# A change to a kernel

A Trainium2 kernel in raw Bass. Each change is traced through the code before it is run; then its result is given, and at the end why.

## The inputs

The reference program's inputs, by name, type and shape:

~~~text
x: float32 [4, 512, 512]
ctx_2048: float32 [4, 64, 512]
mask_BxS2_ik0: int32 [4, 64]
mask_BxS2_bf1: bool [4, 64]
L0_xattn_ln1_scale: float32 [512]
L0_xattn_ln1_offset: float32 [512]
L0_xattn_wq1: float32 [512, 2048]
L0_xattn_bq1: float32 [2048]
L0_xattn_wk1: float32 [512, 2048]
L0_xattn_bk1: float32 [2048]
L0_xattn_wv1: float32 [512, 2048]
L0_xattn_bv1: float32 [2048]
L0_xattn_wo1: float32 [2048, 512]
L0_xattn_bo1: float32 [512]
L0_xattn_bias_k1: float32 [1, 1, 16, 128]
L0_xattn_bias_v1: float32 [1, 1, 16, 128]
L0_xattn_ln2_scale: float32 [512]
L0_xattn_ln2_offset: float32 [512]
L0_xattn_wq2: float32 [512, 2048]
L0_xattn_bq2: float32 [2048]
L0_xattn_wk2: float32 [512, 2048]
L0_xattn_bk2: float32 [2048]
L0_xattn_wv2: float32 [512, 2048]
L0_xattn_bv2: float32 [2048]
L0_xattn_wo2: float32 [2048, 512]
L0_xattn_bo2: float32 [512]
L0_xattn_bias_k2: float32 [1, 1, 16, 128]
L0_xattn_bias_v2: float32 [1, 1, 16, 128]
L0_xattn_ln_mlp_scale: float32 [512]
L0_xattn_ln_mlp_offset: float32 [512]
L0_xattn_w_fc1: float32 [512, 2048]
L0_xattn_b_fc1: float32 [2048]
L0_xattn_w_fc2: float32 [2048, 512]
L0_xattn_b_fc2: float32 [512]
L1_xattn_w_q: float32 [512, 512]
L1_xattn_w_k: float32 [512, 512]
L1_xattn_w_v: float32 [512, 512]
L1_xattn_w_o: float32 [512, 512]
L1_xattn_alpha: float32 []
L2_xattn_q_w: float32 [512, 512]
L2_xattn_q_b: float32 [512]
L2_xattn_kv_w: float32 [512, 1024]
L2_xattn_kv_b: float32 [1024]
L2_xattn_out_w: float32 [512, 512]
L2_xattn_out_b: float32 [512]
L2_xattn_postnorm_w: float32 [512]
L2_xattn_mlp_w1: float32 [512, 2048]
L2_xattn_mlp_b1: float32 [2048]
L2_xattn_mlp_w2: float32 [2048, 512]
L2_xattn_mlp_b2: float32 [512]
L3_xattn_ln1_w: float32 [512]
L3_xattn_ln1_b: float32 [512]
L3_xattn_q_w: float32 [512, 512]
L3_xattn_q_b: float32 [512]
L3_xattn_k_w: float32 [512, 512]
L3_xattn_k_b: float32 [512]
L3_xattn_v_w: float32 [512, 512]
L3_xattn_v_b: float32 [512]
L3_xattn_cproj_w: float32 [512, 512]
L3_xattn_cproj_b: float32 [512]
L3_xattn_ln2_w: float32 [512]
L3_xattn_ln2_b: float32 [512]
L3_xattn_fc_w: float32 [512, 2048]
L3_xattn_fc_b: float32 [2048]
L3_xattn_proj_w: float32 [2048, 512]
L3_xattn_proj_b: float32 [512]
~~~

## The kernel

This version passes the check below. Parts that the changes do not touch are left out, as marked.

~~~python
from contextlib import ExitStack
import concourse.bass as bass
from concourse import mybir
F32 = mybir.dt.float32
F32R = mybir.dt.float32r
I32 = mybir.dt.int32
U8 = mybir.dt.uint8
ALU = mybir.AluOpType
ACT = mybir.ActivationFunctionType
AX = mybir.AxisListType
P = 128
B = 4
S = 512
C = 64
D = 512
KT = D // P
TOK = B * S
TILES = TOK // P
TPB = S // P
CTOK = B * C
F = 2048
FB = F // D
H = 16
HK0 = 128
HG = 4
HD = D // H
# ... lines 27 to 55 left out
class Net:
    def __init__(self, nc, ctx, dram):
        self.nc, self.ctx, self.dram, self.stage_sems = nc, ctx, dram, []
        self.x = self.sbuf("x", [P, TILES, D], F32)
        self.ctx_f = self.sbuf("ctx_f", [P, KT, CTOK], F32)
        self.ident = self.sbuf("ident", [P, P], F32)
        self.columns = self.sbuf("columns", [P, N_COLUMNS], F32)
    def sbuf(self, name, shape, dt, ctx=None):
        return (ctx or self.ctx).enter_context(self.nc.sbuf_tensor(name, shape, dt))
    def psum(self, name, shape, ctx):
        return ctx.enter_context(self.nc.psum_tensor(name, shape, F32))
    def sem(self, name):
        self.stage_sems.append(self.nc.alloc_semaphore(name=name))
        return self.stage_sems[-1]
# ... lines 70 to 103 left out
def l0_attentions(n):
    nc = n.nc
    K1 = C + 1
    W = HG * K1
    SCALE = float(HK0) ** -0.5
    GROUPS = L0_GROUPS
    ALL = len(L0_TAGS) * GROUPS
    KEY_TILE, VALUE_TILE, OUT_TILE, QUERY_TILE, BIAS_TILE, PREP = 0, 4, 8, 16, 32, 36
    LOW, AGAIN, ROW = HG, 2 * HG, 3 * HG
    USE = l0_turned_uses()
    with ExitStack() as mem:
        norm = n.sbuf("l0_norm", [P, KT, TOK], F32, mem)
        wk, wv, wq, wo = (n.sbuf(f"l0_{w}", [P, KT, D], F32, mem) for w in ("wk", "wv", "wqT", "wo"))
        keys = n.sbuf("l0_keys", [P, HG, B, K1], F32, mem)
        values = n.sbuf("l0_values", [P, HG, CTOK], F32, mem)
        key_map = n.sbuf("l0_key_map", [P, KT, B, HG, K1], F32, mem)
# ... lines 120 to 129 left out
        soft = n.sbuf("l0_soft", [P, 2, TPB, HG, K1], F32, mem)
        top, total, inverse = (n.sbuf(f"l0_{w}", [P, 2, TPB * HG], F32, mem) for w in ("top", "total", "inverse"))
        probs = n.sbuf("l0_probs", [P, 2, TPB, HG, C], F32, mem)
# ... lines 133 to 136 left out
        wide = n.psum("l0_wide", [P, TPB, 512], mem)
        turned = n.psum("l0_turned", [P, 2, S], mem)
        added = n.psum("l0_added", [P, 2, D], mem)
# ... lines 140 to 152 left out
        def row_at(b, j):
            here = slice(j % 2 * D, j % 2 * D + D)
# ... lines 155 to 165 left out
        def turned_uses(use):
            return USE[use] // 2 + 1
# ... lines 168 to 171 left out
        def _(sp):
            x = n.dram["x"].rearrange("(t p) d -> p t d", p=P)
            def load_x(b):
                here = slice(b * TPB, (b + 1) * TPB)
# ... lines 176 to 234 left out
        def _(pe):
# ... lines 236 to 261 left out
            def turned_bank(use):
                i = USE[use]
                if i >= 2:
                    pe.wait_ge(turned_out[i % 2], i // 2)
                return turned[:, i % 2, :]
# ... lines 267 to 340 left out
                    pe.wait_ge(s["out_added"], tile - 1)
# ... lines 342 to 407 left out
        def _(act):
# ... lines 409 to 411 left out
            def kind(G, name, count=1, h=0):
                at = COLUMNS[f"{tag_of(G)}_{name}"] + HG * (G % GROUPS) + h
                return n.columns[:, at:at + count]
            def take_keys(G, heads):
                for h in heads:
                    bank = prep_bank(G, KEY_TILE + h)
                    if h == 0:
                        act.copy(keys[:, :, :, C], kind(G, "bias_k", HG).unsqueeze(2).to_broadcast([P, HG, B]))
                    act.activation(keys[:, h, :, 0:C], bank[:, 0:CTOK].rearrange("p (b c) -> p b c", b=B), ACT.Identity,
                                   bias=kind(G, "bk", 1, h)).then_inc(prep_out[h % TPB], 1)
            def take_values(G, heads):
                for h in heads:
                    act.activation(values[:, h, :], prep_bank(G, VALUE_TILE + h)[:, 0:CTOK], ACT.Identity,
                                   bias=kind(G, "bv", 1, h)).then_inc(prep_out[h % TPB], 1)
# ... lines 426 to 431 left out
            def take_query(G, k, h):
                i = QUERY_TILE + HG * k + h
                act.copy(key_map[:, k, :, h, :], prep_bank(G, i)[:, 0:B * K1].rearrange("p (b c) -> p b c", b=B))\
                    .then_inc(prep_out[i % TPB], 1)
# ... lines 436 to 443 left out
            def take_norm(a, b, k):
                use = ("norm", a, b, k)
                act.wait_ge(s["turned_done"], USE[use] + 1)
                act.activation(norm[:, k, b * S:(b + 1) * S], turned[:, USE[use] % 2, :], ACT.Identity,
                               bias=n.col(f"{L0_TAGS[a]}_offset", k), scale=n.col(f"{L0_TAGS[a]}_scale", k))\
                    .then_inc(turned_out[USE[use] % 2], 1)
            def exps(G, b):
                act.wait_ge(s["shifted"], G * B + b + 1)
                act.activation(soft[:, b % 2, :, :, :], soft[:, b % 2, :, :, :], ACT.Exp, scale=SCALE).then_inc(s["exped"], 1)
# ... lines 453 to 506 left out
        def _(dve):
            links = [0]
            def link(instruction, wait=True):
                links[0] += 1
                instruction.then_inc(s["chain"], 1)
                if wait:
                    dve.wait_ge(s["chain"], links[0])
# ... lines 514 to 558 left out
            def shift(G, b, between=lambda step: None):
                i = G * B + b
                flat = soft[:, b % 2, :, :, :].rearrange("p t h c -> p t (h c)")
                add = query_bias[:, b, :, :].rearrange("p h c -> p (h c)").unsqueeze(1).to_broadcast([P, 2, W])
# ... lines 563 to 573 left out
                dve.tensor_reduce(top[:, b % 2, :], whole, AX.X, ALU.max).then_inc(s["chain"], 1)
# ... lines 575 to 579 left out
            def normalise(G, b):
# ... lines 581 to 591 left out
                here = learnt_all[:, b * TPB:(b + 1) * TPB, :, :]
                link(dve.tensor_tensor(here[:, :, :, g], whole[:, :, C].rearrange("p (t h) -> p t h", t=TPB),
                                       inverse[:, b % 2, :].rearrange("p (t h) -> p t h", t=TPB), ALU.mult), g == GROUPS - 1)
                if g == GROUPS - 1:
# ... lines 596 to 599 left out
                    mine = stack[:, :, :, :]
# ... lines 601 to 609 left out
            def add_outs(G, b, first, end):
                for j in range(first, end):
                    tile, t = TPB * (G * B + b) + j, b * TPB + j
                    dve.wait_ge(s["out_done"], tile + 1)
                    dve.tensor_tensor(n.x[:, t, :], added[:, t % 2, :], n.x[:, t, :], ALU.add).then_inc(s["out_added"], 1)
# ... lines 615 to 620 left out
            dve.tensor_copy(n.ctx_f[:, :, :], wide[:, :, 0:CTOK]).then_inc(s["ctx_ready"], 1)
            moments(0, 0)
            moments(0, 1)
            for G in range(ALL):
# ... lines 625 to 639 left out
                normalise(G, 0)
                if first:
                    dve.wait_ge(s["turned_done"], USE["norm", a, 2, KT - 1] + 1)
# ... lines 643 to 646 left out
                normalise(G, 1)
                add_outs(G, 0, 0, 2)
                split_probs(G, 1)
                shift(G, 2, lambda step: add_outs(G, 0, 2 + step, 3 + step))
                normalise(G, 2)
                add_outs(G, 1, 0, 2)
                split_probs(G, 2)
                shift(G, 3, lambda step: add_outs(G, 1, 2 + step, 3 + step))
                if last and G + 1 < ALL:
                    moments(a + 1, 0)
                add_outs(G, 2, 0, 2)
                normalise(G, 3)
                split_probs(G, 3)
                add_outs(G, 2, 2, TPB)
                if last and G + 1 < ALL:
                    moments(a + 1, 1)
# ... lines 663 to 708 stand in the diff
        @block.tensor
        def _(pe):
            def work_bank(use):
                i = WORK[use]
# ... lines 713 to 732 stand in the diff
                    out = work_bank((kind, m))
                    for k in range(KT):
                        last = pe.matmul(out[:, 0:CTOK], w[:, k, m * P:(m + 1) * P], source[:, k, :], start=k == 0, stop=k == KT - 1)
                    last.then_inc(s["work_done"], 1)
            def map_values(two):
                if two == 0:
                    pe.wait_ge(s["wo_loaded"], 16)
                    all_taken("value")
                out = work_bank(("value_map", two))
                for k in range(KT):
                    for e in range(2):
# ... lines 744 to 849 stand in the diff
            def link(instruction):
                links[0] += 1
                instruction.then_inc(s["chain"], 1)
# ... lines 853 to 899 stand in the diff
    KEYS = S + C
    CHUNKS = S // P + 1
    GROUPS = H // 4
    ALL = B * GROUPS
    TILES_OF = 4 * TPB
    RING = 3
    ROW, LAST = 96, 99
    INV = 1.0 / HD
    with ExitStack() as mem:
        wq, wk, wv, wo = weights
        bq_scaled = n.sbuf(f"{tag}_bq_scaled", [P, 16], F32, mem)
        bv_row, bo_row = n.sbuf(f"{tag}_bv_row", [P, D], F32, mem), n.sbuf(f"{tag}_bo_row", [P, D], F32, mem)
        keep = n.sbuf(f"{tag}_keep", [1, CTOK], I32, mem)
        mask = n.sbuf(f"{tag}_mask", [1, CTOK], F32R, mem)
# ... lines 914 to 920 left out
        values = n.sbuf(f"{tag}_values", [P, CHUNKS, D], F32, mem)
# ... lines 922 to 924 left out
        top = n.sbuf(f"{tag}_top", [P, TPB, 4], F32, mem)
        ctx_top = n.sbuf(f"{tag}_ctx_top", [P, TPB, 4], F32, mem)
        top_parts = n.sbuf(f"{tag}_top_parts", [P, TPB, 4, 32], F32, mem)
        inverse = n.sbuf(f"{tag}_inverse", [P, S], F32, mem)
        slot = n.psum(f"{tag}_slot", [P, 2, S], mem)
        ctx_slot = n.psum(f"{tag}_ctx_slot", [P, TPB, P], mem)
        slot_bank = (slot[:, 0, :], slot[:, 1, :], ctx_slot[:, :, :].rearrange("p t c -> p (t c)"))
        work = n.psum(f"{tag}_work", [P, 512], mem)
# ... lines 933 to 935 left out
        stack_loaded = [[n.sem(f"{tag}_stack{a}_{j}_loaded") for j in range(4)] for a in range(2)]
        mask_loaded = [n.sem(f"{tag}_mask{a}_loaded") for a in range(2)]
        s = {k: n.sem(f"{tag}_{k}") for k in (
# ... lines 939 to 966 left out
        def _(sp):
            def load_stack(g):
# ... lines 969 to 975 left out
                for j in range(4):
                    mine = slice(32 * j, 32 * j + 32)
# ... lines 978 to 1042 left out
        def _(pe):
# ... lines 1044 to 1121 left out
            def logits(g, i):
# ... lines 1123 to 1220 left out
        def _(act):
# ... lines 1222 to 1231 left out
            def take_q(g):
# ... lines 1233 to 1235 left out
                act.activation(projected[:, g % 2, 0, 0:S], bank_of(g, 0), ACT.Identity, bias=bq_scaled[:, g % GROUPS:g % GROUPS + 1],
                               scale=INV).then_inc(s["q_out"], 1)
# ... lines 1238 to 1251 left out
            def exps(g, c):
                if CHUNKS * g + c >= RING:
                    act.wait_ge(s["mix_done"], CHUNKS * g + c - RING + 1)
                if c == 3 or c == 4:
                    act.wait_ge(s["pair_summed"], 2 * g + 1)
                elif g:
                    act.wait_ge(s["pair_summed"], 2 * g)
                for j in range(4):
                    use = across_use(g, c, j)
                    act.wait_ge(s["across_done"], use + 1)
                    act.activation(weighed[0:height(c), (CHUNKS * g + c) % RING, j, :], across[0:height(c), use % 2, :], ACT.Exp)\
                        .then_inc(s["across_read"], 1)
                    if turns(g) and c == 0:
                        take_next(g, j)
# ... lines 1266 to 1283 left out
        def _(dve):
# ... lines 1285 to 1298 left out
            def take_values(b):
                for c in range(CHUNKS):
                    dve.wait_ge(s["values_done"], CHUNKS * b + c + 1)
                    dve.tensor_tensor(values[0:height(c), c, :], slot_bank[VALUE_BANK[c]][0:height(c), :], bv_row[0:height(c), :], ALU.add)\
                        .then_inc(s["values_out"], 1)
# ... lines 1304 to 1320 left out
            def invert(g, quarter):
                here = slice(quarter * P, (quarter + 1) * P)
# ... lines 1323 to 1325 left out
            def normalise(g):
                m, b = g % GROUPS, g // GROUPS
                dve.wait_ge(s["inverse_ready"], 4 * (g + 1))
                if b and m == 0:
                    dve.wait_ge(s["out_done"], TPB * b)
                dve.tensor_tensor(mixed[:, m, :], gathered[:, :], inverse[:, :], ALU.mult).then_inc(s["mixed_ready"], 1)
            def add_out(b):
                dve.wait_ge(s["rows_ready"], TPB * (b + 1))
                for t in range(TPB):
                    dve.wait_ge(s["out_done"], TPB * b + t + 1)
                    dve.tensor_tensor(rows[:, t, :], slot_bank[OUT_BANK[t]], rows[:, t, :], ALU.add).then_inc(s["out_added"], 1)
# ... lines 1337 to 1361 left out
def l3_uses():
    work, turned = [("key", m) for m in range(KT)], [("norm", 0, k) for k in range(KT)]
# ... lines 1364 to 1376 left out
    for half in range(2):
# ... lines 1378 to 1381 left out
def l3_attention(n):
    nc = n.nc
    SCALE = float(HD) ** -0.5
    GROUPS, PAIRS = H // 4, H // 2
    WORK, TURNED = l3_uses()
    with ExitStack() as mem:
# ... lines 1388 to 1391 left out
        keys = n.sbuf("l3_keys", [P, GROUPS, B, 4, C], F32, mem)
        values = n.sbuf("l3_values", [P, B, PAIRS, 2 * HD], F32, mem)
        probs = n.sbuf("l3_probs", [P, 2, TPB, H, C], F32, mem)
        probs_T = n.sbuf("l3_probs_T", [P, PAIRS, S], F32, mem)
# ... lines 1396 to 1400 left out
        top, total, inverse = (n.sbuf(f"l3_{w}", [P, 2, H], F32, mem) for w in ("top", "total", "inverse"))
# ... lines 1402 to 1404 left out
        work = n.psum("l3_work", [P, 2, 512], mem)
        score = n.psum("l3_score", [P, 2, H * C], mem)
        turned = n.psum("l3_turned", [P, 2, S], mem)
# ... lines 1408 to 1415 left out
        work_free = [n.sem(f"l3_work_free{i}") for i in range(2)]
        turned_free = [n.sem(f"l3_turned_free{i}") for i in range(2)]
        def work_uses(use):
            return WORK[use] // 2 + 1
        def turned_uses(use):
            return TURNED[use] // 2 + 1
# ... lines 1422 to 1439 left out
        def _(pool):
# ... lines 1441 to 1451 left out
            for b in range(B):
                pool.wait_ge(s["rows_ready"], b + 1)
                for t in range(TPB):
                    here = n.x[:, b * TPB + t, :]
                    pool.tensor_tensor(here, here, bo_row[:, :], ALU.add).then_inc(s["bias_added"], 1)
        @block.tensor
        def _(pe):
# ... lines 1459 to 1463 left out
            def turned_bank(use):
                i = TURNED[use]
                if i >= 2:
                    pe.wait_ge(turned_free[i % 2], i // 2)
                return turned[:, i % 2, :]
# ... lines 1469 to 1502 left out
            def logits(b, t):
# ... lines 1504 to 1518 left out
                    pe.wait_ge(s["probs_ready"], b * TPB + tiles_of(b, half)[-1] + 1)
# ... lines 1520 to 1567 left out
            for b in range(B):
                more = b + 1 < B
# ... lines 1570 to 1603 left out
        def _(act):
            def work_ready(use):
                act.wait_ge(s["work_done"], WORK[use] + 1)
                return work[:, WORK[use] % 2, :]
            def turned_ready(use):
                act.wait_ge(s["turned_done"], TURNED[use] + 1)
# ... lines 1610 to 1613 left out
            def take_norm(b, k):
                use = ("norm", b, k)
                if b and k == 0:
                    act.wait_ge(s["work_done"], WORK["query", b - 1, GROUPS - 1] + 1)
                bank = turned_ready(use)
                affine = {"scale": n.col("l3_scale", k), "bias": n.col("l3_offset", k)}
                act.activation(norm_hi[:, k, :], bank, ACT.Identity, **affine)
                act.activation(bank, bank, ACT.Identity, **affine).then_inc(s["scaled_ready"], 1)
            def take_query(b, m):
                use = ("query", b, m)
                act.activation(queries[:, b % 2, m, :], work_ready(use), ACT.Identity, bias=n.col("l3_bq", m))\
                    .then_inc(work_free[WORK[use] % 2], 1)
            def exps(b, t):
                act.wait_ge(s["shifted"], b * TPB + t + 1)
                act.activation(probs[:, b % 2, t, :, :], probs[:, b % 2, t, :, :], ACT.Exp, scale=SCALE).then_inc(s["exped"], 1)
            def take_turn(b, pair, half=0):
                use, tokens = ("turn", b, pair, half), tokens_of(b, half)
                act.copy(probs_T[:, pair, tokens], turned_ready(use)[:, tokens]).then_inc(turned_free[TURNED[use] % 2], 1)
            def take_mixed(b, m, half=0):
                tokens = tokens_of(b, half)
                act.copy(mixed_hi[:, m, tokens], work_ready(("mix", b, m, half))[:, tokens]).then_inc(s["mixed_high"], 1)
            roots(0)
            act.wait_ge(s["wq_loaded"], 16)
            for k in range(KT):
                act.copy(wq_hi[:, k, :], wq_raw[:, k, :]).then_inc(s["wq_high"], 1)
            for k in range(KT):
                take_norm(0, k)
            for m in range(GROUPS):
                take_query(0, m)
            for b in range(1, B):
                roots(b)
            for b in range(B):
                more = b + 1 < B
                if b:
                    for pair in range(4):
                        take_turn(b - 1, pair)
                    take_mixed(b - 1, 0)
                    take_turn(b - 1, 4)
                    take_turn(b - 1, 5)
                    take_mixed(b - 1, 1)
                    take_turn(b - 1, 6)
# ... lines 1655 to 1668 stand in the diff
                    take_norm(b + 1, 3)
                if not more:
# ... lines 1671 to 1679 stand in the diff
                    take_turn(B - 1, 2 * m + 2, 0)
                    take_turn(B - 1, 2 * m + 3, 0)
                take_mixed(B - 1, m, 0)
            take_turn(B - 1, 0, 1)
            take_turn(B - 1, 1, 1)
            for m in range(GROUPS):
                if m + 1 < GROUPS:
                    take_turn(B - 1, 2 * m + 2, 1)
                    take_turn(B - 1, 2 * m + 3, 1)
                take_mixed(B - 1, m, 1)
        @block.vector
        def _(dve):
            links = [0]
            def link(instruction, wait=True):
                links[0] += 1
                instruction.then_inc(s["chain"], 1)
                if wait:
                    dve.wait_ge(s["chain"], links[0])
            def moments(b):
                for j in range(TPB):
                    link(dve.bn_stats(stats[:, j, :], n.x[:, b * TPB + j, :]), j == TPB - 1)
                for j in range(TPB):
                    link(dve.bn_aggr(mean_var[:, b, j, :], stats[:, j, :]), j == TPB - 1)
                dve.tensor_scalar(second[:, b, :], mean_var[:, b, :, 1], 1e-5, None, ALU.add).then_inc(s["variance_ready"], 1)
            def scale_rows(b):
                dve.wait_ge(s["deviation_ready"], b + 1)
                link(dve.reciprocal(spread[:, b, :], deviation[:, b, :]))
                if b:
                    dve.wait_ge(s["turned_done"], TURNED["norm", b - 1, KT - 1] + 1)
                for j in range(TPB):
                    last = dve.tensor_scalar(rows[:, j, :], n.x[:, b * TPB + j, :], mean_var[:, b, j, 0:1], spread[:, b, j:j + 1],
                                             ALU.subtract, ALU.mult)
                last.then_inc(s["rows_ready"], 1)
            def take_mask():
                dve.wait_ge(s["keep_loaded"], 16)
                dve.tensor_scalar(mask[:, :], keep[:, :], 0.0, -1e30, ALU.is_equal, ALU.mult).then_inc(s["mask_ready"], 1)
            def take_keys(m):
                use = ("key", m)
                if m == 0:
                    dve.wait_ge(s["keys_zeroed"], 1)
                dve.wait_ge(s["work_done"], WORK[use] + 1)
                for j in range(4):
                    mine = slice(32 * j, 32 * j + 32)
                    last = dve.tensor_scalar(keys[mine, m, :, j, :], work[mine, WORK[use] % 2, 0:CTOK].rearrange("p (b c) -> p b c", b=B),
                                             n.col("l3_bk", m)[mine, :], None, ALU.add)
                last.then_inc(work_free[WORK[use] % 2], 1)
            def lows(b, k):
                use = ("norm", b, k)
                dve.wait_ge(s["scaled_ready"], b * KT + k + 1)
                dve.tensor_tensor(norm_lo[:, k, :], turned[:, TURNED[use] % 2, :], norm_hi[:, k, :].bitcast(F32), ALU.subtract)\
                    .then_inc(turned_free[TURNED[use] % 2], 1)
            def take_values(two):
                use = ("value", two)
                if two == 0:
                    dve.wait_ge(s["bv_loaded"], 16)
                    dve.wait_ge(s["values_zeroed"], 1)
                dve.wait_ge(s["work_done"], WORK[use] + 1)
                for e in range(2):
                    here = slice(e * C, (e + 1) * C)
                    for odd in range(2):
                        source = work[here, WORK[use] % 2, :].rearrange("p (a o d) -> p a o d", o=2, d=HD)[:, :, odd, :]
                        bias = bv_row[here, :].rearrange("p (a o d) -> p a o d", o=2, d=HD)[:, :, odd, :]
                        last = dve.tensor_tensor(values[odd * C:(odd + 1) * C, 2 * two + e, :, odd * HD:(odd + 1) * HD], source, bias, ALU.add)
                last.then_inc(work_free[WORK[use] % 2], 1)
            def shift(b, t):
# ... lines 1745 to 1747 left out
                if t == 0 and b >= 2:
                    dve.wait_ge(s["turned_done"], TURNED["turn", b - 2, PAIRS - 1, 0] + 1)
                dve.wait_ge(s["logits_done"], i + 1)
                mine = probs[:, b % 2, t, :, :]
                if i == 0:
                    dve.wait_ge(s["mask_ready"], 1)
                dve.tensor_tensor(mine, score[:, i % 2, :].rearrange("p (h c) -> p h c", h=H),
                                  mask[:, b * C:(b + 1) * C].unsqueeze(1).to_broadcast([P, H, C]), ALU.add).then_inc(s["logits_read"], 1)
                dve.wait_ge(s["logits_read"], i + 1)
                link(dve.tensor_reduce(top[:, t % 2, :], mine, AX.X, ALU.max))
                dve.tensor_tensor(mine, mine, top[:, t % 2, :].unsqueeze(2).to_broadcast([P, H, C]),
                                  ALU.subtract).then_inc(s["shifted"], 1)
            def normalise(b, t):
                mine = probs[:, b % 2, t, :, :]
                dve.wait_ge(s["exped"], b * TPB + t + 1)
                link(dve.tensor_reduce(total[:, t % 2, :], mine, AX.X, ALU.add))
                link(dve.reciprocal(inverse[:, t % 2, :], total[:, t % 2, :]))
                dve.tensor_tensor(mine, mine, inverse[:, t % 2, :].unsqueeze(2).to_broadcast([P, H, C]), ALU.mult)\
                    .then_inc(s["probs_ready"], 1)
            def split_mixed(b, m, half=0):
                use, tokens = ("mix", b, m, half), tokens_of(b, half)
                dve.wait_ge(s["mixed_high"], splits_before(b, half, m) + 1)
                dve.tensor_tensor(mixed_lo[:, m, tokens], work[:, WORK[use] % 2, tokens], mixed_hi[:, m, tokens].bitcast(F32), ALU.subtract)\
                    .then_inc(work_free[WORK[use] % 2], 1)
            def add_out(b, t):
                use = ("out", b, t)
                dve.wait_ge(s["bias_added"], b * TPB + t + 1)
                dve.wait_ge(s["work_done"], WORK[use] + 1)
                dve.tensor_tensor(n.x[:, b * TPB + t, :], work[:, WORK[use] % 2, :], n.x[:, b * TPB + t, :], ALU.add)\
                    .then_inc(work_free[WORK[use] % 2], 1)
# ... lines 1778 to 1780 left out
            lows(0, 0)
            take_keys(0)
            lows(0, 1)
            lows(0, 2)
            take_keys(1)
            lows(0, 3)
            take_keys(2)
            take_keys(3)
            moments(1)
            moments(2)
            moments(3)
            scale_rows(1)
            for b in range(B):
                more = b + 1 < B
                shift(b, 0)
# ... lines 1796 to 1808 stand in the diff
                    lows(b + 1, 3)
                elif more:
                    lows(b + 1, 0)
                    lows(b + 1, 1)
                shift(b, 2)
                if b:
                    add_out(b - 1, 0)
# ... lines 1816 to 1827 stand in the diff
                    add_out(b - 1, 2)
                if not more:
                    add_out(b - 1, 3)
                normalise(b, 2)
                if b + 2 < B:
                    scale_rows(b + 2)
                if not more:
                    for m in range(GROUPS):
                        split_mixed(b, m, 0)
                normalise(b, 3)
                if b and more:
                    add_out(b - 1, 3)
            add_out(B - 1, 0)
            add_out(B - 1, 1)
            for m in range(GROUPS):
                split_mixed(B - 1, m, 1)
            add_out(B - 1, 2)
            add_out(B - 1, 3)
def mlp_stage(n, tag, scale, offset, row, first, second, bias, activation, kind="layer", eps=1e-5, src_dram=None, kept=None, out_dram=None):
    nc = n.nc
    with ExitStack() as mem:
        norm_hi, norm_lo = (n.sbuf(f"{tag}_norm_{w}", [P, KT, TOK], F32R, mem) for w in ("hi", "lo"))
        raw1 = n.sbuf(f"{tag}_raw1", [P, KT, D], F32, mem)
        w1h, w1l = (n.sbuf(f"{tag}_{w}", [P, KT, D], F32R, mem) for w in ("w1h", "w1l"))
        raw2 = n.sbuf(f"{tag}_raw2", [P, KT, D], F32, mem)
        w2h, w2l = (n.sbuf(f"{tag}_{w}", [P, KT, D], F32R, mem) for w in ("w2h", "w2l"))
        hh, hl = (n.sbuf(f"{tag}_{w}", [P, 2, KT, S], F32R, mem) for w in ("hh", "hl"))
        hidden = n.sbuf(f"{tag}_hidden", [P, 2, S], F32, mem)
        rows = (kept if kept is not None else n.sbuf(f"{tag}_rows0", [P, TPB, D], F32, mem), n.sbuf(f"{tag}_rows1", [P, TPB, D], F32, mem))
        bias_row = n.sbuf(f"{tag}_bias_row", [P, D], F32, mem)
        stats = n.sbuf(f"{tag}_stats", [P, B, TPB, 6], F32, mem)
        mean_var = n.sbuf(f"{tag}_mean_var", [P, B, TPB, 2], F32, mem)
        second_moment, deviation, inverse = (n.sbuf(f"{tag}_{w}", [P, B, TPB], F32, mem) for w in ("second", "deviation", "inverse"))
        up, down = n.psum(f"{tag}_up", [P, KT, S], mem), n.psum(f"{tag}_down", [P, TPB, D], mem)
        rows_loaded = [n.sem(f"{tag}_rows_loaded{c}") for c in range(B)] if src_dram is not None else None
        raw1_loaded, raw2_loaded, bias_loaded = n.sem(f"{tag}_raw1_loaded"), n.sem(f"{tag}_raw2_loaded"), n.sem(f"{tag}_bias_loaded")
        chain, variance_ready, deviation_ready = n.sem(f"{tag}_chain"), n.sem(f"{tag}_variance"), n.sem(f"{tag}_deviation")
        rows_ready, tile_turned = n.sem(f"{tag}_rows_ready"), n.sem(f"{tag}_turned")
        scaled_ready, low_ready = n.sem(f"{tag}_scaled"), n.sem(f"{tag}_low")
        w1_high, w1_ready = n.sem(f"{tag}_w1_high"), n.sem(f"{tag}_w1_ready")
        w2_high, w2_ready = n.sem(f"{tag}_w2_high"), n.sem(f"{tag}_w2_ready")
        up_done, hidden_ready = n.sem(f"{tag}_up_done"), n.sem(f"{tag}_hidden_ready")
        hidden_high, hidden_split = n.sem(f"{tag}_hidden_high"), n.sem(f"{tag}_hidden_split")
        down_done, down_added, bias_added = n.sem(f"{tag}_down_done"), n.sem(f"{tag}_down_added"), n.sem(f"{tag}_bias_added")
        stored = n.sem(f"{tag}_stored") if out_dram is not None else None
# ... lines 1873 to 1875 left out
        def turned_bank(c, k):
            return up[:, k, :] if c == 0 else down[:, k, :]
# ... lines 1878 to 2018 left out
        def _(dve):
            links = [0]
            def link(instruction, wait=True):
                links[0] += 1
                instruction.then_inc(chain, 1)
                if wait:
                    dve.wait_ge(chain, links[0])
# ... lines 2026 to 2052 left out
            def lows(c):
                for k in range(KT):
                    here = slice(c * S, (c + 1) * S)
                    dve.wait_ge(scaled_ready, c * KT + k + 1)
                    dve.tensor_tensor(norm_lo[:, k, here], turned_bank(c, k), norm_hi[:, k, here].bitcast(F32), ALU.subtract)\
                        .then_inc(low_ready, 1)
# ... lines 2059 to 2129 left out
def l1_and_l2(n):
    with ExitStack() as mem:
# ... lines 2132 to 2134 left out
        mlp_stage(n, "l2m", "l2_scale", None, "l2_b2", "l2_fc1", "l2_fc2", "l2_b1", ACT.Gelu_apprx_tanh,
                  kind="rms", eps=1e-6, src_dram=n.dram["l2_rows"], kept=rows)
# ... lines 2137 to 2141 left out
def kernel(**inputs):
# ... lines 2143 to 2176 left out
    dram = {k: nc.dram_tensor(f"in_{k}", v.shape, types[str(v.dtype)], kind="ExternalInput").ap() for k, v in arrays.items()}
    dram["out"] = nc.dram_tensor("out_0", (TOK, D), F32, kind="ExternalOutput").ap()
    for tag in ("l0a", "l0b"):
        dram[f"{tag}_scratch"] = nc.dram_tensor(f"{tag}_scratch", (H, D), F32).ap()
    dram["l2_rows"] = nc.dram_tensor("l2_rows_dram", (P, TILES, D), F32).ap()
# ... lines 2182 to 2184 left out
~~~

## The check

Each version is built for the chip and then run in the instruction-level simulator with its race detector on. The run must end, and the outputs must be finite and agree with the reference within bounds. A version can fail by a data race, a semaphore race, a deadlock, NaN or inf, wrong values, a read of memory that it has not written, or a refusal by the build. The simulator fills memory that was never written with NaN and refuses most reads of bytes that still belong to an earlier tile.

## Change 1, to the kernel above

~~~diff
--- before.py
+++ after.py
@@ -663,46 +663,47 @@
                 add_outs(G, 3, 0, TPB)
 def l1_uses():
     work = [(kind, m) for kind in ("key", "value", "key_map") for m in range(KT)] + [("value_map", 0), ("value_map", 1)]
-    turned = [("x", b, k) for b in (0, 1) for k in range(KT)]
-    turned += [("x", 2, k) for k in range(KT)]
-    turned += [("x", 3, k) for k in range(KT)]
-    turned += [("probs", b) for b in range(B)]
-    return {use: i for i, use in enumerate(work)}, {use: i for i, use in enumerate(turned)}
+    wide = [("x", b, k) for b in range(B) for k in range(KT)]
+    return {use: i for i, use in enumerate(work)}, {use: i for i, use in enumerate(wide)}
 def l1_attention(n, preload):
     nc = n.nc
     SCALE = float(D) ** -0.5
-    WORK, TURNED = l1_uses()
+    WORK, WIDE = l1_uses()
+    PER_BANK = len(WIDE) // 4
     with ExitStack() as mem:
         wk, wv, wq, wo = (n.sbuf(f"l1_{w}", [P, KT, D], F32, mem) for w in ("wkT", "wvT", "wq", "woT"))
         alpha = n.sbuf("l1_alpha", [P, 1], F32, mem)
         turned_x = n.sbuf("l1_turned_x", [P, 2, KT, S], F32, mem)
         keys, values, key_map = (n.sbuf(f"l1_{w}", [P, KT, CTOK], F32, mem) for w in ("keys", "values", "key_map"))
-        value_map = n.sbuf("l1_value_map", [P, B, D], F32, mem)
+        value_map = n.sbuf("l1_value_map", [P, B, 2, D], F32R, mem)
         soft = n.sbuf("l1_soft", [P, 2, TPB, C], F32, mem)
         top, total, inverse = (n.sbuf(f"l1_{w}", [P, 2, TPB], F32, mem) for w in ("top", "total", "inverse"))
-        probs = n.sbuf("l1_probs", [P, 2, TPB, C], F32, mem)
-        probs_T = n.sbuf("l1_probs_T", [P, 2, TPB // 2, P], F32, mem)
+        probs = n.sbuf("l1_probs", [P, 2, TPB, 2, C], F32, mem)
+        probs_T = n.sbuf("l1_probs_T", [P, 2, S], F32R, mem)
         work = n.psum("l1_work", [P, 2, 512], mem)
         score = n.psum("l1_score", [P, 2, 512], mem)
-        turned = n.psum("l1_turned", [P, 2, S], mem)
-        added = n.psum("l1_added", [P, 2, D], mem)
+        wide = n.psum("l1_wide", [P, 4, S], mem)
         s = {k: n.sem(f"l1_{k}") for k in (
-            "alpha_loaded", "wk_loaded", "wv_loaded", "wq_loaded", "wo_loaded", "preloaded", "work_done", "turned_done", "logits_done",
-            "chain", "shifted", "exped", "probs_ready", "out_done", "out_added")}
+            "alpha_loaded", "wk_loaded", "wv_loaded", "wq_loaded", "wo_loaded", "preloaded", "work_done", "wide_done", "logits_done",
+            "map_high", "map_ready", "map_copied", "chain", "shifted", "exped", "probs_ready", "probs_turned", "probs_high", "probs_taken",
+            "out_done", "out_added")}
         work_free = [n.sem(f"l1_work_free{i}") for i in range(2)]
-        turned_free = [n.sem(f"l1_turned_free{i}") for i in range(2)]
+        wide_free = [n.sem(f"l1_wide_free{i}") for i in range(4)]
         def work_uses(use):
             return WORK[use] // 2 + 1
-        def turned_uses(use):
-            return TURNED[use] // 2 + 1
+        def half_of(b):
+            return slice(b % 2 * C, b % 2 * C + C)
         block = mem.enter_context(nc.Block())
         @block.sync
         def _(sp):
+            sp.dma_start(alpha[:, :], n.dram["alpha"].to_broadcast([P, 1])).then_inc(s["alpha_loaded"], 16)
             sp.dma_start(wk[:, :, :], n.block("l1_wkT")).then_inc(s["wk_loaded"], 16)
             sp.dma_start(wv[:, :, :], n.block("l1_wvT")).then_inc(s["wv_loaded"], 16)
             sp.dma_start(wq[:, :, :], n.block("l1_wq")).then_inc(s["wq_loaded"], 16)
-            sp.dma_start(alpha[:, :], n.dram["alpha"].to_broadcast([P, 1])).then_inc(s["alpha_loaded"], 16)
             sp.dma_start(wo[:, :, :], n.block("l1_woT")).then_inc(s["wo_loaded"], 16)
+            for b in range(B):
+                sp.wait_ge(s["map_ready"], b + 1)
+                sp.dma_start(value_map[half_of(b + 1), b, :, :].bitcast(F32), value_map[half_of(b), b, :, :].bitcast(F32)).then_inc(s["map_copied"], 16)
             for buffer, dram in preload:
                 sp.dma_start(buffer, dram).then_inc(s["preloaded"], 16)
             sp.wait_ge(s["preloaded"], 16 * len(preload))
@@ -713,20 +714,17 @@
                 if i >= 2:
                     pe.wait_ge(work_free[i % 2], i // 2)
                 return work[:, i % 2, :]
-            def turned_bank(use):
-                i = TURNED[use]
-                if i >= 2:
-                    pe.wait_ge(turned_free[i % 2], i // 2)
-                return turned[:, i % 2, :]
             def all_taken(kind):
                 for m in (KT - 2, KT - 1):
                     pe.wait_ge(work_free[WORK[kind, m] % 2], work_uses((kind, m)))
             def turn_x(b):
                 for k in range(KT):
-                    out = turned_bank(("x", b, k))
+                    i = WIDE["x", b, k]
+                    if i >= 4:
+                        pe.wait_ge(wide_free[i % 4], i // 4)
                     for j in range(TPB):
-                        last = pe.transpose(out[:, j * P:(j + 1) * P], n.x[:, b * TPB + j, k * P:(k + 1) * P], n.ident[:, :])
-                    last.then_inc(s["turned_done"], 1)
+                        last = pe.transpose(wide[:, i % 4, j * P:(j + 1) * P], n.x[:, b * TPB + j, k * P:(k + 1) * P], n.ident[:, :])
+                    last.then_inc(s["wide_done"], 1)
             def project(kind, w, loaded, source):
                 pe.wait_ge(s[loaded], 16)
                 for m in range(KT):
@@ -744,106 +742,117 @@
                         b = 2 * two + e
                         last = pe.matmul(out[e * C:(e + 1) * C, :], values[:, k, b * C:(b + 1) * C], wo[:, k, :], start=k == 0, stop=k == KT - 1)
                 last.then_inc(s["work_done"], 1)
-            def logits(b):
-                if b == 0:
-                    all_taken("key_map")
-                for k in (KT - 2, KT - 1):
-                    pe.wait_ge(turned_free[TURNED["x", b, k] % 2], turned_uses(("x", b, k)))
-                if b >= 2:
-                    pe.wait_ge(s["shifted"], b - 1)
-                for j in range(TPB):
+            def logits(b, j):
+                if j == 0:
+                    if b == 0:
+                        all_taken("key_map")
                     for k in range(KT):
-                        last = pe.matmul(score[:, b % 2, j * C:(j + 1) * C], turned_x[:, b % 2, k, j * P:(j + 1) * P],
-                                         key_map[:, k, b * C:(b + 1) * C], start=k == 0, stop=k == KT - 1)
-                last.then_inc(s["logits_done"], 1)
+                        i = WIDE["x", b, k]
+                        pe.wait_ge(wide_free[i % 4], i // 4 + 1)
+                    if b >= 2:
+                        pe.wait_ge(s["shifted"], b - 1)
+                for k in range(KT):
+                    last = pe.matmul(score[:, b % 2, j * C:(j + 1) * C], turned_x[:, b % 2, k, j * P:(j + 1) * P],
+                                     key_map[:, k, b * C:(b + 1) * C], start=k == 0, stop=k == KT - 1)
+                if j == TPB - 1:
+                    last.then_inc(s["logits_done"], 1)
             def turn_probs(b):
                 pe.wait_ge(s["probs_ready"], b + 1)
-                out = turned_bank(("probs", b))
-                for i in range(TPB // 2):
-                    last = pe.transpose(out[:, i * P:(i + 1) * P], probs[:, b % 2, 2 * i:2 * i + 2, :].rearrange("p t c -> p (t c)"), n.ident[:, :])
-                last.then_inc(s["turned_done"], 1)
-            def outs(b):
-                use = ("probs", b)
-                pe.wait_ge(turned_free[TURNED[use] % 2], turned_uses(use))
-                if b % 2 == 0:
-                    use = ("value_map", b // 2)
-                    pe.wait_ge(work_free[WORK[use] % 2], work_uses(use))
+                if b >= 2:
+                    pe.wait_ge(s["probs_taken"], b - 1)
+                else:
+                    pe.wait_ge(wide_free[b % 2], PER_BANK)
                 for t in range(TPB):
-                    half = slice(t % 2 * C, t % 2 * C + C)
-                    if b or t >= 2:
-                        pe.wait_ge(s["out_added"], b * TPB + t - 1)
-                    pe.matmul(added[:, t % 2, :], probs_T[half, b % 2, t // 2, :], value_map[half, b, :], start=True, stop=True)\
-                        .then_inc(s["out_done"], 1)
+                    last = pe.transpose(wide[:, b % 2, t * P:(t + 1) * P], probs[:, b % 2, t, :, :].rearrange("p two c -> p (two c)"), n.ident[:, :])
+                last.then_inc(s["probs_turned"], 1)
+            def out(b, t):
+                if t == 0:
+                    pe.wait_ge(s["probs_taken"], b + 1)
+                    pe.wait_ge(s["map_copied"], 16 * (b + 1))
+                use = b * TPB + t
+                bank = 2 + use % 2
+                if use < 2:
+                    pe.wait_ge(wide_free[bank], PER_BANK)
+                else:
+                    pe.wait_ge(s["out_added"], use - 1)
+                left = probs_T[:, b % 2, t * P:(t + 1) * P]
+                pe.matmul(wide[:, bank, :], left, value_map[:, b, 0, :], start=True, stop=False)
+                pe.matmul(wide[:, bank, :], left, value_map[:, b, 1, :], start=False, stop=True).then_inc(s["out_done"], 1)
             turn_x(0)
             turn_x(1)
             project("key", wk, "wk_loaded", n.ctx_f)
             project("value", wv, "wv_loaded", n.ctx_f)
             all_taken("key")
             project("key_map", wq, "wq_loaded", keys)
-            logits(0)
             map_values(0)
+            for j in range(TPB):
+                logits(0, j)
+            for j in range(TPB):
+                logits(1, j)
             turn_x(2)
-            logits(1)
             map_values(1)
             turn_x(3)
-            turn_probs(0)
-            outs(0)
-            logits(2)
-            turn_probs(1)
-            outs(1)
-            logits(3)
+            for b in range(2):
+                turn_probs(b)
+                logits(b + 2, 0)
+                for t in range(TPB):
+                    if t + 1 < TPB:
+                        logits(b + 2, t + 1)
+                    out(b, t)
             turn_probs(2)
-            outs(2)
+            for t in range(TPB):
+                out(2, t)
             turn_probs(3)
-            outs(3)
+            for t in range(TPB):
+                out(3, t)
         @block.scalar
         def _(act):
-            def take(kind, to):
+            def take_work(kind, to):
                 for m in range(KT):
                     use = (kind, m)
                     act.wait_ge(s["work_done"], WORK[use] + 1)
-                    act.copy(to[:, m, :], work[:, WORK[use] % 2, 0:CTOK]).then_inc(work_free[WORK[use] % 2], 1)
+                    if kind == "value":
+                        last = act.activation(to[:, m, :], work[:, WORK[use] % 2, 0:CTOK], ACT.Identity, scale=alpha[:, :])
+                    else:
+                        last = act.copy(to[:, m, :], work[:, WORK[use] % 2, 0:CTOK])
+                    last.then_inc(work_free[WORK[use] % 2], 1)
             def take_x(b):
                 for k in (0, 2):
-                    use = ("x", b, k)
-                    act.wait_ge(s["turned_done"], TURNED[use] + 1)
+                    i = WIDE["x", b, k]
+                    act.wait_ge(s["wide_done"], i + 1)
                     if b >= 2:
                         act.wait_ge(s["logits_done"], b - 1)
-                    act.copy(turned_x[:, b % 2, k, :], turned[:, TURNED[use] % 2, :]).then_inc(turned_free[TURNED[use] % 2], 1)
-            def take_value_map(two):
+                    act.copy(turned_x[:, b % 2, k, :], wide[:, i % 4, :]).then_inc(wide_free[i % 4], 1)
+            def high_map(two):
                 use = ("value_map", two)
                 act.wait_ge(s["work_done"], WORK[use] + 1)
-                for e in range(2):
-                    here = slice(e * C, (e + 1) * C)
-                    for half in range(2):
-                        last = act.activation(value_map[half * C:(half + 1) * C, 2 * two + e, :], work[here, WORK[use] % 2, :], ACT.Identity,
-                                              scale=alpha[here, :])
-                last.then_inc(work_free[WORK[use] % 2], 1)
+                for b in (2 * two, 2 * two + 1):
+                    act.copy(value_map[half_of(b), b, 0, :], work[half_of(b), WORK[use] % 2, :]).then_inc(s["map_high"], 1)
             def exps(b):
                 act.wait_ge(s["shifted"], b + 1)
                 act.activation(soft[:, b % 2, :, :], soft[:, b % 2, :, :], ACT.Exp, scale=SCALE).then_inc(s["exped"], 1)
-            def take_probs(b):
-                use = ("probs", b)
-                act.wait_ge(s["turned_done"], TURNED[use] + 1)
-                act.copy(probs_T[:, b % 2, :, :].rearrange("p i c -> p (i c)"), turned[:, TURNED[use] % 2, 0:TPB // 2 * P])\
-                    .then_inc(turned_free[TURNED[use] % 2], 1)
+            def high_probs(b):
+                act.wait_ge(s["probs_turned"], b + 1)
+                if b >= 2:
+                    act.wait_ge(s["out_done"], (b - 1) * TPB)
+                act.copy(probs_T[:, b % 2, :], wide[:, b % 2, :]).then_inc(s["probs_high"], 1)
+            act.wait_ge(s["alpha_loaded"], 16)
             take_x(0)
             take_x(1)
-            take("key", keys)
-            take("key_map", key_map)
-            act.wait_ge(s["alpha_loaded"], 16)
+            take_work("value", values)
+            take_work("key_map", key_map)
+            high_map(0)
             exps(0)
-            take_value_map(0)
+            exps(1)
             take_x(2)
-            exps(1)
-            take_value_map(1)
+            high_map(1)
             take_x(3)
-            take_probs(0)
+            high_probs(0)
             exps(2)
-            take_probs(1)
+            high_probs(1)
             exps(3)
-            take_probs(2)
-            take_probs(3)
+            high_probs(2)
+            high_probs(3)
         @block.vector
         def _(dve):
             links = [0]
@@ -853,47 +862,71 @@
                 dve.wait_ge(s["chain"], links[0])
             def take_x(b):
                 for k in (1, 3):
-                    use = ("x", b, k)
-                    dve.wait_ge(s["turned_done"], TURNED[use] + 1)
+                    i = WIDE["x", b, k]
+                    dve.wait_ge(s["wide_done"], i + 1)
                     if b >= 2:
                         dve.wait_ge(s["logits_done"], b - 1)
-                    dve.tensor_copy(turned_x[:, b % 2, k, :], turned[:, TURNED[use] % 2, :]).then_inc(turned_free[TURNED[use] % 2], 1)
-            def take_values():
+                    dve.tensor_copy(turned_x[:, b % 2, k, :], wide[:, i % 4, :]).then_inc(wide_free[i % 4], 1)
+            def take_keys():
                 for m in range(KT):
-                    use = ("value", m)
+                    use = ("key", m)
                     dve.wait_ge(s["work_done"], WORK[use] + 1)
-                    dve.tensor_copy(values[:, m, :], work[:, WORK[use] % 2, 0:CTOK]).then_inc(work_free[WORK[use] % 2], 1)
-            def softmax(b):
+                    dve.tensor_copy(keys[:, m, :], work[:, WORK[use] % 2, 0:CTOK]).then_inc(work_free[WORK[use] % 2], 1)
+            def low_map(two):
+                use = ("value_map", two)
+                for b in (2 * two, 2 * two + 1):
+                    dve.wait_ge(s["map_high"], b + 1)
+                    dve.tensor_tensor(value_map[half_of(b), b, 1, :], work[half_of(b), WORK[use] % 2, :],
+                                      value_map[half_of(b), b, 0, :].bitcast(F32), ALU.subtract).then_inc(s["map_ready"], 1)
+            def low_probs(b):
+                dve.wait_ge(s["probs_high"], b + 1)
+                low = slice(C, P)
+                dve.tensor_tensor(probs_T[low, b % 2, :], wide[low, b % 2, :], probs_T[low, b % 2, :].bitcast(F32), ALU.subtract)\
+                    .then_inc(s["probs_taken"], 1)
+            def rows_max(b):
                 u = b % 2
-                mine = score[:, u, 0:TPB * C].rearrange("p (t c) -> p t c", t=TPB)
                 dve.wait_ge(s["logits_done"], b + 1)
-                link(dve.tensor_reduce(top[:, u, :], mine, AX.X, ALU.max))
-                dve.tensor_tensor(soft[:, u, :, :], mine, top[:, u, :].unsqueeze(2).to_broadcast([P, TPB, C]), ALU.subtract)\
+                link(dve.tensor_reduce(top[:, u, :], scores(b), AX.X, ALU.max))
+                dve.tensor_tensor(soft[:, u, :, :], scores(b), top[:, u, :].unsqueeze(2).to_broadcast([P, TPB, C]), ALU.subtract)\
                     .then_inc(s["shifted"], 1)
+            def scores(b):
+                return score[:, b % 2, 0:TPB * C].rearrange("p (t c) -> p t c", t=TPB)
+            def normalise(b):
+                u = b % 2
                 dve.wait_ge(s["exped"], b + 1)
                 link(dve.tensor_reduce(total[:, u, :], soft[:, u, :, :], AX.X, ALU.add))
                 link(dve.reciprocal(inverse[:, u, :], total[:, u, :]))
                 if b >= 2:
-                    dve.wait_ge(s["turned_done"], TURNED["probs", b - 2] + 1)
-                dve.tensor_tensor(probs[:, u, :, :], soft[:, u, :, :], inverse[:, u, :].unsqueeze(2).to_broadcast([P, TPB, C]), ALU.mult)\
-                    .then_inc(s["probs_ready"], 1)
+                    dve.wait_ge(s["probs_turned"], b - 1)
+                dve.tensor_tensor(probs[:, u, :, :, :], soft[:, u, :, :].unsqueeze(2).to_broadcast([P, TPB, 2, C]),
+                                  inverse[:, u, :].unsqueeze(2).unsqueeze(3).to_broadcast([P, TPB, 2, C]), ALU.mult).then_inc(s["probs_ready"], 1)
             def add_outs(b):
                 for j in range(TPB):
                     t = b * TPB + j
                     dve.wait_ge(s["out_done"], t + 1)
-                    dve.tensor_tensor(n.x[:, t, :], added[:, t % 2, :], n.x[:, t, :], ALU.add).then_inc(s["out_added"], 1)
+                    dve.tensor_tensor(n.x[:, t, :], wide[:, 2 + t % 2, :], n.x[:, t, :], ALU.add).then_inc(s["out_added"], 1)
             take_x(0)
             take_x(1)
-            take_values()
-            softmax(0)
+            take_keys()
+            low_map(0)
+            rows_max(0)
+            rows_max(1)
+            normalise(0)
             take_x(2)
-            softmax(1)
+            normalise(1)
+            low_map(1)
             take_x(3)
+            low_probs(0)
             add_outs(0)
-            softmax(2)
+            rows_max(2)
+            normalise(2)
+            low_probs(1)
             add_outs(1)
-            softmax(3)
+            rows_max(3)
+            normalise(3)
+            low_probs(2)
             add_outs(2)
+            low_probs(3)
             add_outs(3)
 def l2_attention_stage(n, tag, weights, rows):
     nc = n.nc
@@ -1655,14 +1688,17 @@
                     take_turn(b - 1, 7)
                     take_mixed(b - 1, 2)
                     take_mixed(b - 1, 3)
+                if b == 0:
+                    take_norm(b + 1, 0)
+                    take_norm(b + 1, 1)
                 exps(b, 0)
                 exps(b, 1)
-                if more:
+                if b == 0:
+                    take_norm(b + 1, 2)
+                    take_norm(b + 1, 3)
+                elif more:
                     take_norm(b + 1, 0)
                     take_norm(b + 1, 1)
-                    if b == 0:
-                        take_norm(b + 1, 2)
-                        take_norm(b + 1, 3)
                 exps(b, 2)
                 if more and b:
                     take_norm(b + 1, 2)
@@ -1671,9 +1707,12 @@
                     for pair in range(4):
                         take_turn(b, pair, 0)
                     take_mixed(b, 0, 0)
+                if b == 0:
+                    take_query(b + 1, 0)
+                    take_query(b + 1, 1)
                 exps(b, 3)
                 if more:
-                    for m in range(GROUPS):
+                    for m in range(0 if b else 2, GROUPS):
                         take_query(b + 1, m)
             for m in range(1, GROUPS):
                 if m + 1 < GROUPS:
@@ -1796,13 +1835,13 @@
                 if b:
                     split_mixed(b - 1, 0)
                     split_mixed(b - 1, 1)
+                else:
+                    lows(b + 1, 0)
+                    lows(b + 1, 1)
                 shift(b, 1)
                 if b:
                     split_mixed(b - 1, 2)
                     split_mixed(b - 1, 3)
-                if b == 0:
-                    lows(b + 1, 0)
-                    lows(b + 1, 1)
                 normalise(b, 0)
                 if b == 0:
                     lows(b + 1, 2)
@@ -1816,12 +1855,13 @@
                     if more:
                         lows(b + 1, 2)
                         lows(b + 1, 3)
+                        add_out(b - 1, 1)
                 else:
                     take_values(0)
                 normalise(b, 1)
-                if b:
+                if not more:
                     add_out(b - 1, 1)
-                else:
+                if b == 0:
                     take_values(1)
                 shift(b, 3)
                 if b:
~~~

### Trace

1. Hunks in order.
 - `l1_uses`: `turned` becomes `wide`, 16 uses, `PER_BANK` = 4.
 - Buffers: `value_map` becomes [P, B, 2, D] F32R, `probs` gets a doubled axis, `probs_T` becomes [P, 2, S] F32R. `turned` and `added` merge into `wide` [P, 4, S].
 - Semaphores: `map_high`, `map_ready`, `map_copied`, `probs_turned`, `probs_high`, `probs_taken`, `wide_done`, `wide_free[0..3]`.
 - sync: `alpha` loads first; four SBUF-to-SBUF DMAs on `map_copied` precede the preload.
 - PE: `logits(b, j)`, `turn_probs`, `out`, new order.
 - ACT: scaled value copy, `high_map`, `high_probs`.
 - DVE: `take_keys`, `low_map`, `low_probs`, `rows_max`, `normalise`.
 - l3 ACT: `take_norm(1, 0..3)` and `take_query(1, 0..1)` move earlier. l3 DVE: `lows(1, 0..1)` and `add_out(b - 1, 1)` move earlier.

2. PSUM. `work` 2, `score` 2 and `wide` 4 make 8 banks of 2 KiB, which is all of them. For `wide`, i = 4b + k, so bank = k. `turn_x(0)` waits for nothing; `turn_x(1)` waits `wide_free[k]` ≥ 1, and `turn_x(3)` ≥ 3. ACT frees banks 0 and 2, DVE banks 1 and 3, so each semaphore has one incrementing engine. `logits(2, 0)` waits for 3 on each bank, which is the copy of x for b = 2.

3. Can probabilities or outputs overwrite a bank of x? `turn_probs(0)` and `turn_probs(1)` wait `wide_free[b % 2], PER_BANK`, that is 4, the copy for b = 3. `out` uses 0 and 1 wait for 4 on banks 2 and 3. Use 2 waits `out_added` ≥ 1, so use 0 has been added; use 15 waits ≥ 14, so use 13 has. `turn_probs(2)` waits `probs_taken` ≥ 1, and `low_probs(0)` itself waited for `probs_high` ≥ 1, so both readers of bank 0 are finished.

4. Work banks. Uses run key 0-3, value 4-7, key_map 8-11, value_map 12-13. Use 12 waits `work_free[0]` ≥ 6 and exactly six earlier uses fall in bank 0. Keys are now released by DVE and values by ACT, but use 4 is not produced until `work_free[0]` ≥ 2, so the increments stay in turn. Value_map no longer releases its bank; no use 14 exists and the wait in the old `outs` goes too.

5. `high_map(0)` reads partitions 0-63 for b = 0, then 64-127 for b = 1, while `low_map` may read 0-63 of the same bank. Is this a collision? The Trainium skill's PSUM page says different quadrants of one bank may be accessed together. `low_map` for a given b waits `map_high` ≥ b + 1, so the two engines never read the same quadrant at once.

6. Arithmetic. `probs` duplicated over `two` transposes to the same 64 rows twice. Rows 0-63 of `probs_T` hold the high part, and rows 64-127 become `wide` minus the high part. With both halves of `value_map` equal, the two matmuls give (hi + lo)·vhi + (hi + lo)·vlo. `alpha` moves into `values`, which is linear, and `alpha_loaded` is waited for before `take_work("value", values)`. The values are right if both halves are in place.

7. Operands. The `normalise` multiply has three free dimensions, [TPB, 2, C]. `low_probs` has one PSUM and one SBUF tensor, both from partition 64. The two F32R matmul operands agree in dtype, and their writers are ACT and DVE with F32R outputs plus a bit-copying DMA. No refusal is visible. SBUF grows by 12 KiB (`value_map` 8, `probs` 2, `probs_T` 2); the total with preload buffers cannot be formed.

8. Other reuse. `probs_T[:, 0]` is rewritten by `high_probs(2)` after `out_done` ≥ 4, so all outs of b = 0 are done. `probs[:, 0]` is rewritten by `normalise(2)` after `probs_turned` ≥ 1. `turned_x[:, 0]` is rewritten after `logits_done` ≥ 1. `score[:, 0]` is rewritten after `shifted` ≥ 1.

9. l1 progress. PE: `map_values(0)`, logits 0 and 1, `turn_x(2)`, `map_values(1)`, `turn_x(3)`, `turn_probs(0)`. ACT's `high_map(0)`, `exps(0)`, `exps(1)`, `take_x(2)` and DVE's `low_map(0)`, `rows_max(0)`, `rows_max(1)`, `normalise(0)`, `take_x(2)` follow the same sequence. In the loop all four `logits(2, j)` are issued before `out(0, 3)`, and `out(0, 2)` needs `out_added` ≥ 1 from `add_outs(0)`, which comes before `rows_max(2)`. No cycle appears.

10. The new DMAs: `sp.wait_ge(s["map_ready"], b + 1)`, then `sp.dma_start(value_map[half_of(b + 1), b, ...], value_map[half_of(b), b, ...]).then_inc(s["map_copied"], 16)`. The sources are complete: `map_ready` rises after the low write, and that write waited for the high one. What identifies completion to the reader? `out(b, 0)` does `pe.wait_ge(s["map_copied"], 16 * (b + 1))`.
 - Trip b = 0: copy 0 is issued at `map_ready` ≥ 1.
 - Trip b = 1: copy 1 is issued at `map_ready` ≥ 2. No wait on `map_copied` stands between them on sync, and `low_map(0)` raises `map_ready` twice in succession.
 - `out(0, 0)` waits for 16 while copy 0 and copy 1 may both be in flight.

11. Does the sync queue order the completions? The Trainium skill's DMA page says completion is not FIFO per issuing engine, and that two DMAs in flight on one semaphore can let a threshold pass before the earlier one has landed, because the later one's early engine increments fill the count. So 16 can be a mix from copies 0 and 1. Nor does anything hold copy 1 back until PE has passed its wait: `map_ready` 2 depends only on `map_high` 2 and work bank 0, never on `out(0, 0)`.
 - For b = 1, the threshold 32 can likewise mix in increments of copies 2 and 3, whose issue needs only `low_map(1)`, ahead of `low_probs(0)` on DVE. For b = 2, 48 can be met with copy 3's increments.
 - Only 64, for b = 3, needs every copy complete.
 This is a wait that different increments can meet, and the matmul behind it could also read an uncopied half. The neighbouring stages shown give some repeated loads separate semaphores (`stack_loaded`, `mask_loaded`, `rows_loaded`).

12. l3. `lows(1, 0)` and `lows(1, 1)` now sit between `shift(0, 0)` and `shift(0, 1)`, and `take_norm(1, 0)` precedes `exps(0, 0)`. PE can reach `norm, 1, 0` if at most three logits come first, since two score banks plus `shift(0, 0)` allow that; PE's order is in omitted lines. `take_query(1, 0)` ahead of `exps(0, 3)` needs `lows(1, 3)` and probably the value banks, all on DVE before `shift(0, 3)`. The earlier `add_out(b - 1, 1)` keeps its `work_done` and `bias_added` waits. No printed line shows a cycle.

13. Weighing. Bank reuse, splitting and the l1 order close. `map_copied` does not: intermediate thresholds on one semaphore over unordered DMAs, whose overlap no line prevents. The unread data behind it is a consequence of the same wait. A cycle in l3 is only a possibility resting on unseen lines. The forecast is a semaphore race on `map_copied`.

Verdict before the run: it fails with a semaphore race (chance of passing: 22 in 100).

### Result

The version failed with a semaphore race.

~~~text
SemaphoreRace: PE (I-8712) waits for semaphore $111 l1_map_copied >= 16, which can be met by SP (I-8475) (incremented it to 16) and also by SP (I-8481) (incremented it to 64): on hardware the wait may pass after either.
~~~

## Trying a fix

Step 11 found it: $111 is `map_copied`, PE (I-8712) is the wait of `out(0, 0)` for 16, and the 64 of SP (I-8481) is the fourth copy's increment. Sync must hold each copy until the previous one has landed; one wait does that without another semaphore.

~~~diff
--- before.py
+++ after.py
@@ -705,4 +705,5 @@
                 sp.wait_ge(s["map_ready"], b + 1)
                 sp.dma_start(value_map[half_of(b + 1), b, :, :].bitcast(F32), value_map[half_of(b), b, :, :].bitcast(F32)).then_inc(s["map_copied"], 16)
+                sp.wait_ge(s["map_copied"], 16 * (b + 1))
             for buffer, dram in preload:
                 sp.dma_start(buffer, dram).then_inc(s["preloaded"], 16)
~~~

Copy b + 1 is now issued only after copy b has given all 16 increments, so 16, 32, 48 and 64 each have one meaning for PE. A copy needs nothing further once issued, so sync cannot block on the new wait, and no SBUF or semaphore is added. What remains is a second fault that this one hid, chiefly in the reordered l3 code, whose PE order is left out. Chance of passing: 85 in 100.

The patched version passed the check.

The run confirms that nothing else fails this check; the patched version was not run on a chip. The patch cures the race but adds more order than needed: the four copies can no longer overlap, and the preload DMAs now start after the last one has landed. "Sync must hold each copy" is too strong: one semaphore per copy, with PE waiting on that copy's own, would serve without this order. The printed lines show no second place to mend.

## Why change 1 failed

For a wait for at least a count of DMA increments, an uncounted DMA increment is safe only when it is ordered after the wait or after the increments that the wait counted. The copies had neither order; the new sync wait gives the second. Before the change ACT wrote both halves of `value_map`, and `outs` waited on `work_free`, so no DMA was involved.

A chip could be harmed: the Trainium skill's DMA page reports stale partitions on trn2 from two DMAs in flight on one semaphore. Here the matmuls in `out` could read a half not yet landed (not run).

The trace in hindsight. Steps 10 and 11 decided it. Step 11 illustrated the first wait with copies 0 and 1, while the message names the first and the fourth; its own remark that `low_map(1)` comes ahead of `low_probs(0)` already allows that pair.

One slip: step 1 says "`take_norm(1, 0..3)` and `take_query(1, 0..1)` move earlier", but norms 2 and 3 stay between `exps(b, 1)` and `exps(b, 2)`; of the norms, 0 and 1 move.

Step 12 rested on left-out PE lines. The patch leaves the l3 code of change 1 as it is, and the patched version passes, which settles that doubt, and the unformed SBUF total of step 7, for this check.

To carry over. When a change puts several DMAs on one semaphore and a consumer waits for intermediate multiples of 16, check whether a later DMA can be issued before those that the wait counts have fully landed. If it can, and the consumer's wait is not ordered before that issue, the count does not say which DMA has landed.
